# A change to a kernel

A Trainium2 kernel in raw Bass. Each change is traced through the code before it is run; then its result is given, and at the end why.

## The inputs

The reference program's inputs, by name, type and shape:

~~~text
x: float32 [12500, 256]
src: int32 [200000]
dst: int32 [200000]
edge_weight: float32 [200000]
L0_gnn_W: float32 [256, 256]
L0_gnn_b: float32 [256]
L0_gnn_W1: float32 [256, 256]
L0_gnn_b1: float32 [256]
L0_gnn_W2: float32 [256, 256]
L0_gnn_b2: float32 [256]
L0_mix_w_qkv: float32 [256, 768]
L0_mix_b_qkv: float32 [768]
L0_mix_kln_g: float32 [32]
L0_mix_kln_b: float32 [32]
L0_mix_vln_g: float32 [32]
L0_mix_vln_b: float32 [32]
L0_mix_w1: float32 [256, 256]
L0_mix_b1: float32 [256]
L0_mix_w2: float32 [256, 256]
L0_mix_b2: float32 [256]
L0_ffn_gamma: float32 [256]
L0_ffn_beta: float32 [256]
L0_ffn_Wr: float32 [256, 8]
L0_ffn_br: float32 [8]
L0_ffn_W1: float32 [8, 256, 512]
L0_ffn_b1: float32 [8, 512]
L0_ffn_W2: float32 [8, 512, 256]
L0_ffn_b2: float32 [8, 256]
~~~

## The kernel

This version passes the check below. Parts that the changes do not touch are left out, as marked.

~~~python
from contextlib import ExitStack
import concourse.bass as bass
from concourse import mybir
P = 128
N_NODES, D, N_EDGES = 12500, 256, 200000
HEADS, HEADC = 8, 32
N_EXPERTS, HIDDEN = 8, 512
EPS = 1e-5
DC = D // P
HC = HIDDEN // P
BLOCKS = -(-N_NODES // P)
assert BLOCKS % 2 == 0
NODES = BLOCKS * P
PAIRS = BLOCKS // 2
COLS = 16
EDGE_COLS = BLOCKS * COLS
assert EDGE_COLS * P >= N_EDGES
STEP_TILES = 16
STEPS = 104
TILES = STEPS * STEP_TILES
assert TILES >= N_EDGES // P + BLOCKS
SLOTS = COLS + 1
DST_BITS = 14
assert NODES <= 1 << DST_BITS
RING = 4
assert STEPS <= P and STEPS % 2 == 0 and STEPS >= BLOCKS and STEP_TILES % (2 * RING) == 0
HEADS_PER_CHUNK = P // HEADC
# ... lines 28 to 40 stand in the diff
AX = mybir.AxisListType
def start_after(eng, sem, count):
    if not isinstance(count, int) or count > 0:
        eng.wait_ge(sem, count)
class Shared:
    pass
def gps_layer(nc, A, out):
    with ExitStack() as whole:
# ... lines 49 to 51 left out
        def sem(name):
            k.sems.append(nc.alloc_semaphore(name=name))
            return k.sems[-1]
# ... lines 55 to 58 left out
        k.sem, k.phase_done = sem, phase_done
        k.sb = lambda name, shape, dt=F32, ctx=whole: ctx.enter_context(nc.sbuf_tensor(name, shape, dt))
# ... lines 61 to 67 left out
        k.y_rows = nc.dram_tensor("y_rows", [P * X_TILES, D], F32).ap()
        k.iota_row = k.sb("iota_row", [P, P])
        k.ident = k.sb("ident", [P, P])
        k.ones = k.sb("ones", [P, P])
        k.eps = k.sb("eps", [P, 1])
        k.arena = k.sb("arena", [P, 7 * DC * D])
# ... lines 74 to 100 left out
    sb = lambda name, shape, dt=F32: k.sb(name, shape, dt, ctx)
# ... lines 102 to 112 left out
    s.keep = sb("keep", [P, BLOCKS, SLOTS])
    s.onehot = sb("onehot", [P, 2, BLOCKS, SLOTS])
    s.count = sb("count", [P, 2, BLOCKS, SLOTS])
# ... lines 116 to 119 left out
def setup(k, s):
    nc, A = k.nc, k.A
    with ExitStack() as ctx:
        sb = lambda name, shape, dt=F32: k.sb(name, shape, dt, ctx)
# ... lines 124 to 133 left out
        tri = sb("tri", [P, P])
# ... lines 135 to 139 left out
        total_i = sb("total_i", [P, BLOCKS], I32)
        tiles_i = sb("tiles_i", [P, BLOCKS], I32)
        tiles_f = sb("tiles_f", [P, BLOCKS])
        tile_end = sb("tile_end", [P, BLOCKS])
        tile_start = sb("tile_start", [P, BLOCKS])
# ... lines 145 to 159 left out
        prefix_done, wT_ready, wT_copied = k.sem("prefix_done"), k.sem("wT_ready"), k.sem("wT_copied")
# ... lines 161 to 163 left out
        rows = lambda w: w.rearrange("(c p) n -> p c n", p=P)
# ... lines 165 to 348 left out
    ctx = ExitStack()
    with ctx:
        sb = lambda name, shape, dt=F32: k.sb(name, shape, dt, ctx)
# ... lines 352 to 360 left out
        pos = sb("pos", [P, COLS], I32)
        lane = sb("lane", [P, COLS], I32)
# ... lines 363 to 570 left out
def degrees_and_weights(k):
    nc, A = k.nc, k.A
    BUFS = 4
    with ExitStack() as ctx:
        sb = lambda name, shape, dt=F32: k.sb(name, shape, dt, ctx)
# ... lines 576 to 591 left out
        got = [k.sem(f"got{b}") for b in range(BUFS)]
# ... lines 593 to 600 left out
        with nc.Block() as block:
# ... lines 602 to 613 left out
            def _(act):
# ... lines 615 to 617 left out
                for c in range(CHUNKS):
                    act.wait_ge(got[c % BUFS], 16 * (c // BUFS + 1))
                    for t in range(CHUNK):
                        n = c * CHUNK + t
                        act.activation(k.acc[:, n, :], rows_in[:, c % BUFS, t, :], ACT.Copy,
                                       scale=k.dinv[:, n:n + 1]).then_inc(scaled, 1)
            @block.gpsimd
            def _(pool):
                pool.memset(headmask[:, :], 0.0).then_inc(mask_made, 1)
                pool.wait_ge(mask_made, 1)
                for h in range(HEADS_PER_CHUNK):
                    cut = slice(h * HEADC, (h + 1) * HEADC)
                    pool.memset(headmask[cut, cut], 1.0 / N_NODES).then_inc(mask_made, 1)
            @block.vector
            def _(dve):
# ... lines 633 to 639 left out
                dve.tensor_tensor(k.dinv[:, :], inverse[:, :], positive[:, :], ALU.mult).then_inc(dinv_done, 1)
# ... lines 641 to 644 left out
                dve.tensor_scalar(t1[:, :, :], k.vk[:, :, :], hg, None, ALU.mult).then_inc(kv_step, 1)
                dve.tensor_scalar(col[:, :], k.vsum[:, :], hg, None, ALU.mult).then_inc(kv_step, 1)
                dve.tensor_scalar(t3[:, 0, 0:1], hb, float(N_NODES), None, ALU.mult).then_inc(kv_step, 1)
                dve.wait_ge(kv_step, 3)
                dve.scalar_tensor_tensor(out=t2[:, :, :], in0=k.ksum[:, :, :], scalar=hb, in1=t1[:, :, :],
                                         op0=ALU.mult, op1=ALU.add).then_inc(kv_step, 1)
                dve.tensor_scalar(k.vsum[:, :], col[:, :], t3[:, 0, 0:1], None, ALU.add).then_inc(kv_step, 1)
                dve.wait_ge(kv_step, 5)
                for c in range(DC):
                    dve.tensor_tensor(by_head(t1, c), by_head(t2, c), g, ALU.mult).then_inc(kv_step, 1)
                dve.wait_ge(kv_step, 5 + DC)
                for c in range(DC):
                    dve.scalar_tensor_tensor(out=by_head(t3, c), in0=b, scalar=k.vsum[:, c:c + 1], in1=by_head(t1, c),
                                             op0=ALU.mult, op1=ALU.add).then_inc(kv_step, 1)
                dve.wait_ge(kv_step, 5 + 2 * DC)
                dve.wait_ge(mask_made, 1 + HEADS_PER_CHUNK)
                for c in range(DC):
                    dve.tensor_tensor(kvT[:, c, :], t3[:, c, :], headmask[:, :], ALU.mult).then_inc(kvT_done, 1)
# ... lines 663 to 684 left out
def node_phases(k, ctx):
    k.acc = k.sb("acc", [P, BLOCKS, D], F32, ctx)
    degrees_and_weights(k)
    k.phase_done()
# ... lines 689 to 695 stand in the diff
        k.expert_parts = lambda up, down: (
            up[:, 0:DC * HIDDEN].rearrange("p (c n) -> p c n", c=DC), up[:, DC * HIDDEN:UP],
            down[:, 0:HC * D].rearrange("p (c n) -> p c n", c=HC), down[:, HC * D:DOWN])
        k.expert_words = k.sb("expert_words", [P, X_TRIPS], I32, inner)
        k.gb = k.sb("gb", [P, 2, DC], F32, inner)
        k.weights_in = k.nc.alloc_semaphore(name="weights_in")
        k.ids = k.sb("ids", [P, X_TILES + X_UNROLL], I32, inner)
        with ExitStack() as routing:
            k.logits = k.sb("logits", [P, BLOCKS, N_EXPERTS], F32, routing)
# ... lines 705 to 713 left out
def gather_and_mix(k):
    nc, A = k.nc, k.A
    with ExitStack() as ctx:
        sb = lambda name, shape, dt=F32: k.sb(name, shape, dt, ctx)
        recs = sb("recs", [P, TILES + STEP_TILES, 2], I32)
        idx = sb("idx", [P, 2, STEP_TILES], I32)
# ... lines 720 to 722 left out
        rows = sb("rows", [P, STEP_TILES, D])
# ... lines 724 to 733 left out
        recs_in, cleared = k.sem("recs_in"), k.sem("cleared")
        got = [k.sem(f"row_in{t}") for t in range(STEP_TILES)]
        in_x = [k.sem(f"x2_in{h}") for h in range(2)]
        in_xn = [k.sem(f"xn2_in{h}") for h in range(2)]
        part_out = [k.sem(f"part_out{h}") for h in range(2)]
        (idx_done, loci_done, loc_done, ewt_done, pick_done, seg_done, added, xT2_done, xT2_copied, h_done,
         gelu_done, o_done, skip_done, skip2_done, part_done, gather_held) = (
            k.sem(name) for name in ("idx_done loci_done loc_done ewt_done pick_done seg_done added xT2_done xT2_copied h_done "
# ... lines 742 to 747 left out
        with nc.Block() as block:
            @block.sync
            def _(sp):
# ... lines 751 to 754 left out
                with sp.Fori(0, PAIRS) as i:
                    for h in range(2):
# ... lines 757 to 759 left out
                        sp.dma_start(x[:, h:h + 1, :], by_block(A["x"])[:, bass.ds(n + AHEAD, 1), :]).then_inc(in_x[h], 16)
                        sp.dma_start(xn[:, h:h + 1, :],
                                     by_block(k.xn_dram)[:, bass.ds(n + AHEAD, 1), :]).then_inc(in_xn[h], 16)
# ... lines 763 to 770 left out
            def _(pool):
                with pool.Fori(0, STEPS // 2) as i:
                    for h in range(2):
                        pool.wait_ge(idx_done, 2 * i + h + 1)
                        for t in range(STEP_TILES):
                            pool.wait_ge(seg_done, (2 * i + h) * STEP_TILES + t + 1)
                            pool.sem_inc(gather_held, 1)
                            pool.indirect_dma_start(
                                out=rows[:, t, :], out_offset=None, in_=k.table,
                                in_offset=bass.IndirectOffsetOnAxis(idx[:, h, t:t + 1], 0),
                                bounds_check=NODES - 1, oob_is_err=False).then_inc(got[t], 16)
            @block.scalar
            def _(act):
                with act.Fori(0, PAIRS) as i:
                    for h in range(2):
# ... lines 786 to 792 left out
                        for f in range(DC):
                            act.activation(hT[:, f, :], ps_h[:, f * P:(f + 1) * P], ACT.Gelu,
                                           bias=k.mix_c[:, f:f + 1]).then_inc(gelu_done, 1)
# ... lines 796 to 891 left out
def head(k):
# ... lines 893 to 895 left out
    with ExitStack() as ctx:
        sb = lambda name, shape, dt=F32: k.sb(name, shape, dt, ctx)
# ... lines 898 to 920 left out
        def trips(eng, body):
            for i in range(PEELED):
                body(i, [s for s in range(STAGES) if i >= s])
            with eng.Fori(PEELED, PAIRS) as i:
                body(i, range(STAGES))
            for i in range(PAIRS, PAIRS + STAGES - 1):
                body(i, [s for s in range(STAGES) if i - s < PAIRS])
        with nc.Block() as block:
# ... lines 929 to 931 left out
                def body(i, stages):
                    if 2 in stages:
                        j = i - 2
                        sp.wait_ge(xl_done, 2 * j + 2)
                        sp.dma_start(by_block(k.ffn_rows)[:, bass.ds(2 * j, 2), :], xl[:, :, :]).then_inc(rows_out, 16)
                    if 1 in stages:
                        j = i - 1
                        sp.wait_ge(x1_done, j + 1)
                        sp.dma_start(part[:, :, :], by_block(k.part_dram)[:, bass.ds(2 * j + 2, 2), :]).then_inc(in_part, 16)
# ... lines 941 to 944 left out
            def _(act):
# ... lines 946 to 959 left out
                def body(i, stages):
                    if 0 in stages:
                        start_after(act, h7T_done, i)
                        for h in both:
                            act.activation(h7[:, h:h + 1, :], k.acc[:, bass.ds(2 * i + h, 1), :], ACT.Copy,
                                           scale=k.dinv[:, bass.ds(2 * i + h, 1)]).then_inc(h7_done, 1)
                    if 1 in stages:
                        j = i - 1
                        act.wait_ge(hid_done, j + 1)
                        start_after(act, gout_done, j)
                        for f in range(DC):
                            act.activation(rT[:, f, :], halves(ps_h)[:, f, :], ACT.Relu,
                                           bias=k.gcn_c[:, f:f + 1]).then_inc(relu_done, 1)
                    if 2 in stages:
                        j = i - 2
                        act.wait_ge(mv_done, 2 * j + 2)
                        start_after(act, rstd_done, j)
                        act.activation(std[:, :], mv[:, :, 1], ACT.Sqrt, bias=eps2[:, :], scale=1.0 + EPS).then_inc(std_done, 1)
                    if 3 in stages:
                        j = i - 3
                        act.wait_ge(f_done, j + 1)
                        start_after(act, lg_done, j)
                        for c in range(DC):
                            act.activation(fT[:, c, :], halves(ps_f)[:, c, :], ACT.Identity, scale=k.gb[:, 0, c:c + 1],
                                           bias=k.gb[:, 1, c:c + 1]).then_inc(fT_copied, 1)
                    if 0 in stages:
                        act.wait_ge(h7T_done, i + 1)
                        start_after(act, hid_done, i)
                        act.activation(hT[:, :, :], halves(ps_T), ACT.Copy).then_inc(h7T_copied, 1)
                trips(act, body)
            @block.vector
            def _(dve):
                dve.memset(eps2[:, :], EPS * EPS).then_inc(eps2_made, 1)
                dve.wait_ge(consts_in, 64)
                def body(i, stages):
                    if 2 in stages:
                        j = i - 2
                        dve.wait_ge(x1_done, j + 1)
                        dve.sem_inc(held, 1)
                        for h in both:
                            dve.bn_stats(stats[:, h, :], k.acc[:, bass.ds(2 * j + h, 1), :][:, 0, :]).then_inc(stats_done, 1)
                        dve.wait_ge(stats_done, 2 * j + 2)
                        dve.sem_inc(held, 1)
                        for h in both:
                            dve.bn_aggr(mv[:, h, :], stats[:, h, :]).then_inc(mv_done, 1)
                        dve.wait_ge(std_done, j + 1)
                        dve.reciprocal(rstd[:, :], std[:, :]).then_inc(rstd_done, 1)
                        start_after(dve, rows_out, 16 * j)
                        start_after(dve, f_done, j)
                        dve.wait_ge(rstd_done, j + 1)
                        for h in both:
                            dve.tensor_scalar(xl[:, h:h + 1, :], k.acc[:, bass.ds(2 * j + h, 1), :], mv[:, h, 0:1],
                                              rstd[:, h:h + 1], ALU.subtract, ALU.mult).then_inc(xl_done, 1)
                    if 3 in stages:
                        j = i - 3
                        dve.wait_ge(lg_done, j + 1)
                        dve.tensor_tensor(k.logits[:, bass.ds(2 * j, 2), :],
                                          ps_l[:, 0:2 * N_EXPERTS].rearrange("p (h e) -> p h e", h=2),
                                          br[:, :].unsqueeze(1).to_broadcast([P, 2, N_EXPERTS]), ALU.add).then_inc(lgb_done, 1)
                    if 1 in stages:
                        j = i - 1
                        dve.wait_ge(gout_done, j + 1)
                        dve.wait_ge(in_part, 16 * (j + 1))
                        dve.tensor_tensor(k.acc[:, bass.ds(2 * j, 2), :], halves(ps_o), part[:, :, :], ALU.add).then_inc(x1_done, 1)
                trips(dve, body)
            @block.tensor
            def _(pe):
                pe.wait_ge(consts_in, 64)
                def turn(bank, rows):
# ... lines 1029 to 1032 left out
                def body(i, stages):
# ... lines 1034 to 1042 left out
                    if 3 in stages:
# ... lines 1044 to 1046 left out
                        turn(ps_f, xl).then_inc(f_done, 1)
                    if 0 in stages:
                        pe.wait_ge(h7_done, 2 * i + 2)
                        start_after(pe, h7T_copied, i)
                        turn(ps_T, h7).then_inc(h7T_done, 1)
# ... lines 1052 to 1060 left out
                    if 3 in stages:
# ... lines 1062 to 1064 left out
                        for h in both:
                            for c in range(DC):
                                last = pe.matmul(ps_l[:, h * N_EXPERTS:(h + 1) * N_EXPERTS], fT[:, c, h * P:(h + 1) * P],
                                                 wr[:, c, :], start=(c == 0), stop=(c == DC - 1))
                        last.then_inc(lg_done, 1)
                trips(pe, body)
def route(k):
    nc = k.nc
    with ExitStack() as ctx:
        sb = lambda name, shape, dt=F32: k.sb(name, shape, dt, ctx)
        rev = sb("rev", [P, N_EXPERTS])
# ... lines 1076 to 1098 stand in the diff
        tile_e = sb("tile_e", [P, X_TILES + X_UNROLL])
        word = sb("word4", [P, X_TRIPS])
        row_id = sb("row_id", [P, BLOCKS], I32)
# ... lines 1102 to 1120 stand in the diff
        with nc.Block() as block:
            @block.scalar
# ... lines 1123 to 1128 stand in the diff
                pool.memset(keep[:, :, 1:], 1.0).then_inc(made, 1)
                pool.memset(keep[:, :, 0:1], 0.0).then_inc(made, 1)
                pool.iota(tile_no_i[:, :], pattern=[[1, X_TILES + X_UNROLL]], base=0, channel_multiplier=0).then_inc(made, 1)
                pool.iota(row_id[:, :], pattern=[[P, BLOCKS]], base=0, channel_multiplier=1).then_inc(made, 1)
                pool.wait_ge(tri_made, 1)
                pool.affine_select(out=tri[:, :], in_=tri[:, :], compare_op=ALU.is_gt, fill=0.0,
                                   base=0, pattern=[[1, P]], channel_multiplier=-1).then_inc(made, 1)
            @block.vector
            def _(dve):
                steps = [0]
                def after_last(op):
                    op.then_inc(step, 1)
                    steps[0] += 1
                    dve.wait_ge(step, steps[0])
                after_last(dve.tensor_scalar(rev[:, :], k.iota_row[:, 0:N_EXPERTS], -1.0, float(N_EXPERTS), ALU.mult, ALU.add))
                rev_all = rev[:, :].unsqueeze(1).to_broadcast(shape)
                for j in range(TOP):
                    after_last(dve.tensor_reduce(best[:, j, :], logits, AX.X, ALU.max))
# ... lines 1147 to 1156 stand in the diff
                                       ALU.add).then_inc(counted, 1)
                dve.wait_ge(e2_done, 1)
                after_last(dve.tensor_scalar(den[:, :], e2[:, :], 1.0, None, ALU.add))
# ... lines 1160 to 1176 stand in the diff
                dve.tensor_copy(ident_no, row_id[:, :]).then_inc(routed, 1)
                dve.tensor_copy(tile_no, tile_no_i[:, :]).then_inc(routed, 1)
# ... lines 1179 to 1225 stand in the diff
    with ExitStack() as ctx:
        sb = lambda name, shape, dt=F32: k.sb(name, shape, dt, ctx)
        spans = iter(range(0, k.arena.shape[1], D))
        def room(slots, columns):
            taken = [next(spans) for _ in range(slots * columns // D)]
            return k.arena[:, taken[0]:taken[0] + slots * columns].rearrange("p (s n) -> p s n", s=slots)
        xrow = room(X_UNROLL, D)
# ... lines 1233 to 1242 stand in the diff
        (idx_done, x_done, xT_copied, up_copied, down_copied, hid_done, gelu_done, down_done, y_done,
         held) = (
            k.sem("tile_" + name) for name in (
                "idx_done x_done xT_copied up_copied down_copied hid_done gelu_done down_done y_done "
# ... lines 1247 to 1262 stand in the diff
                def body(t, u, i):
                    sp.wait_ge(y_done, t + 1)
                    sp.dma_start(k.y_rows[bass.ds(t * P, P), :], y[:, u % 2, :]).then_inc(y_out[u % 2], 16)
                trips(sp, body)
                for j in range(2):
                    sp.wait_ge(y_out[j], 16 * X_TILES // 2)
            @block.gpsimd
            def _(pool):
                def body(t, u, i):
                    pool.wait_ge(idx_done, t + 1)
                    pool.sem_inc(held, 1)
# ... lines 1274 to 1280 stand in the diff
                    act.wait_ge(x_done, t + 1)
                    start_after(act, hid_done, t - 1)
                    for c in range(DC):
                        act.activation(xT[:, slot, c * P:(c + 1) * P], ps_x[slot][:, c * P:(c + 1) * P], ACT.Identity,
                                       scale=k.gb[:, 0, c:c + 1], bias=k.gb[:, 1, c:c + 1]).then_inc(xT_copied, 1)
                transposed(0, 0)
                def body(t, u, i):
                    slot = u % 2
                    if not (isinstance(t, int) and t + 1 == X_TILES):
                        transposed(t + 1, 1 - slot)
                    act.wait_ge(hid_done, t + 1)
                    start_after(act, down_done, t - 1)
                    for c in range(HC):
                        act.activation(hT[:, slot, c * P:(c + 1) * P], ps_h[slot][:, c * P:(c + 1) * P], ACT.Gelu,
                                       bias=parts[slot][1][:, c:c + 1]).then_inc(gelu_done, 1)
                trips(act, body)
            @block.vector
            def _(dve):
                for u in range(X_UNROLL):
                    dve.tensor_copy(idx[:, u:u + 1], ids[:, u:u + 1]).then_inc(idx_done, 1)
                dve.wait_ge(k.weights_in, 16 * N_WEIGHTS)
                def finish(t, slot, uses):
# ... lines 1303 to 1315 stand in the diff
                    start_after(dve, gelu_done, HC * t)
                    dve.tensor_copy(up_now[:, 1 - slot:2 - slot, :], k.up_all[:, bass.ds(e[1], 1), :]).then_inc(up_copied, 1)
                    dve.wait_ge(x_done, t + 1)
# ... lines 1319 to 1325 stand in the diff
                def turn(t, u, i):
                    pe.wait_ge(got[u], 16 * (i + 1))
                    start_after(pe, xT_copied, DC * (t - 1))
                    for c in range(DC):
                        last = pe.transpose(ps_x[u % 2][:, c * P:(c + 1) * P], xrow[:, u, c * P:(c + 1) * P], k.ident[:, :])
                    last.then_inc(x_done, 1)
                def down(t, slot):
# ... lines 1333 to 1335 left out
                    for c in range(HC):
                        last = pe.matmul(ps_y[slot][:, 0:D], hT[:, slot, c * P:(c + 1) * P], parts[slot][2][:, c, :],
                                         start=(c == 0), stop=(c == HC - 1))
                    last.then_inc(down_done, 1)
                turn(0, 0, 0)
                def body(t, u, i):
                    slot = u % 2
                    if not (isinstance(t, int) and t + 1 == X_TILES):
                        turn(t + 1, (u + 1) % X_UNROLL, i + (u + 1) // X_UNROLL)
                    pe.wait_ge(xT_copied, DC * t + DC)
                    pe.wait_ge(up_copied, t + 1)
                    start_after(pe, gelu_done, HC * (t - 1))
                    for c in range(HC):
                        for d in range(DC):
                            last = pe.matmul(ps_h[slot][:, c * P:(c + 1) * P], parts[slot][0][:, d, c * P:(c + 1) * P],
                                             xT[:, slot, d * P:(d + 1) * P], start=(d == 0), stop=(d == DC - 1))
                    last.then_inc(hid_done, 1)
                    if not (isinstance(t, int) and t == 0):
                        down(t - 1, 1 - slot)
                trips(pe, body)
                down(X_TILES - 1, (X_TILES - 1) % 2)
def combine(k):
    nc = k.nc
    with ExitStack() as ctx:
        sb = lambda name, shape, dt=F32: k.sb(name, shape, dt, ctx)
        idx = sb("idx6", [P, 2, TOP, CHUNK], I32)
        rows = sb("rows6", [P, 2, TOP, CHUNK, D])
        got = [k.sem(f"y_in{h}") for h in range(2)]
# ... lines 1364 to 1412 stand in the diff
    "kln_b": "L0_mix_kln_b", "vln_g": "L0_mix_vln_g", "vln_b": "L0_mix_vln_b", "mix_w1": "L0_mix_w1",
    "mix_b1": "L0_mix_b1", "mix_w2": "L0_mix_w2", "mix_b2": "L0_mix_b2", "gamma": "L0_ffn_gamma",
    "beta": "L0_ffn_beta", "Wr": "L0_ffn_Wr", "br": "L0_ffn_br", "W1": "L0_ffn_W1", "b1": "L0_ffn_b1",
    "W2": "L0_ffn_W2", "b2": "L0_ffn_b2",
# ... lines 1417 to 1440 left out
~~~

## The check

Each version is built for the chip and then run in the instruction-level simulator with its race detector on. The run must end, and the outputs must be finite and agree with the reference within bounds. A version can fail by a data race, a semaphore race, a deadlock, NaN or inf, wrong values, a read of memory that it has not written, or a refusal by the build. The simulator fills memory that was never written with NaN and refuses most reads of bytes that still belong to an earlier tile.

## Change 1, to the kernel above

~~~diff
--- before.py
+++ after.py
@@ -28,13 +28,19 @@
 AHEAD = 2
 TOP = 2
 X_UNROLL = 4
-X_TILES = -(-(BLOCKS * TOP + N_EXPERTS - 1) // X_UNROLL) * X_UNROLL
+HALVES = 2
+HALF = BLOCKS // HALVES
+GROUPS = HALVES * N_EXPERTS
+HALF_TILES = HALF * TOP + N_EXPERTS - 1
+X_TILES = -(-(BLOCKS * TOP + GROUPS - 1) // X_UNROLL) * X_UNROLL
 X_TRIPS = X_TILES // X_UNROLL
 UP = DC * HIDDEN + HC
 DOWN = HC * D + D
 CHUNK = 7
 CHUNKS = BLOCKS // CHUNK
 assert CHUNKS * CHUNK == BLOCKS and CHUNKS % 2 == 0
+HALF_CHUNKS = HALF // CHUNK
+assert HALF_CHUNKS * CHUNK == HALF and HALF_CHUNKS % 2 == 1
 F32, I32, BF16 = mybir.dt.float32, mybir.dt.int32, mybir.dt.bfloat16
 ALU = mybir.AluOpType
 ACT = mybir.ActivationFunctionType
@@ -689,7 +695,7 @@
     gather_and_mix(k)
     k.phase_done()
     k.gate_w = k.sb("gate_w", [P, TOP, BLOCKS], F32, ctx)
-    k.pos = k.sb("pos4", [P, TOP, BLOCKS], I32, ctx)
+    k.pos = k.sb("pos4", [P, HALVES, TOP, HALF], I32, ctx)
     with ExitStack() as inner:
         k.up_all = k.sb("up_all", [P, N_EXPERTS, UP], F32, inner)
         k.down_all = k.sb("down_all", [P, N_EXPERTS, DOWN], F32, inner)
@@ -1076,23 +1082,25 @@
         best = sb("best", [P, TOP, BLOCKS])
         first = sb("first", [P, BLOCKS])
         score = sb("score", [P, BLOCKS, N_EXPERTS])
-        hit = sb("hit", [P, N_EXPERTS, TOP, BLOCKS])
+        hit = sb("hit", [P, GROUPS, TOP, HALF])
         gap = sb("gap", [P, BLOCKS])
         e2, den = gap, first
         tri = sb("tri4", [P, P])
         flat = lambda t: t.rearrange("p e i -> p (e i)")
         hit_flat = hit[:, :, :, :].rearrange("p e j b -> p (e j b)")
-        SLOT = 2 * TOP
-        size = N_EXPERTS * TOP * BLOCKS
-        keep, count = (k.arena[:, n * size:(n + 1) * size].rearrange("p (e i) -> p e i", e=N_EXPERTS) for n in range(2))
+        SLOT = HALVES * TOP
+        LANES_BY_ACT = [f * TOP for f in range(HALVES)]
+        LANES_BY_DVE = [slot for slot in range(SLOT) if slot not in LANES_BY_ACT]
+        size = GROUPS * TOP * HALF
+        keep, count = (k.arena[:, n * size:(n + 1) * size].rearrange("p (e i) -> p e i", e=GROUPS) for n in range(2))
         rest = k.arena[:, 2 * size:]
         place, tile_no = rest[:, 0:TOP * BLOCKS], rest[:, TOP * BLOCKS:TOP * BLOCKS + X_TILES + X_UNROLL]
-        total_i = sb("total4_i", [P, N_EXPERTS], I32)
-        tiles_i = sb("tiles4_i", [P, N_EXPERTS], I32)
-        tiles = sb("tiles4", [P, N_EXPERTS])
-        tile_end = sb("tile4_end", [P, N_EXPERTS])
-        tile_start = sb("tile4_start", [P, N_EXPERTS])
-        base = sb("base4", [P, N_EXPERTS])
+        total_i = sb("total4_i", [P, GROUPS], I32)
+        tiles_i = sb("tiles4_i", [P, GROUPS], I32)
+        tiles = sb("tiles4", [P, GROUPS])
+        tile_end = sb("tile4_end", [P, GROUPS])
+        tile_start = sb("tile4_start", [P, GROUPS])
+        base = sb("base4", [P, GROUPS])
         lane_i = place.bitcast(I32)
         tile_i = sb("tile4", [P, TOP * BLOCKS], I32)
         tile_no_i = sb("tile_no_i", [P, X_TILES + X_UNROLL], I32)
@@ -1102,19 +1110,23 @@
         spare = flat(keep)
         lane, tile, ident_no = (spare[:, n * 256:n * 256 + w] for n, w in enumerate((TOP * BLOCKS, TOP * BLOCKS, BLOCKS)))
         zeros = spare[:, 768:768 + X_TILES]
+        minus_lane = spare[:, 1024:1024 + TOP * BLOCKS]
+        distance = spare[:, 1280:1280 + HALVES * P].rearrange("p (m n) -> p m n", m=HALVES)
         at_lane = hit_flat[:, 0:SLOT * P].rearrange("p (s n) -> p s n", s=SLOT)
         at_tile = hit_flat[:, SLOT * P:SLOT * (P + X_TILES)].rearrange("p (s n) -> p s n", s=SLOT)
         ps_n = k.ps("ps4_n", [P, 512], ctx)
         ps_id = k.ps("ps4_id", [P, 512], ctx)
         (step, gap_done, e2_done, tri_made, made, counted, prefix_done, routed, lane_made, tile_made, placed,
-         all_placed, zeros_made) = (
+         all_placed, zeros_made, lanes_ready, distance_made, act_made) = (
             k.sem("route_" + name) for name in (
                 "step gap_done e2_done tri_made made counted prefix_done routed lane_made tile_made placed "
-                "all_placed zeros_made").split())
+                "all_placed zeros_made lanes_ready distance_made act_made").split())
         shape = [P, BLOCKS, N_EXPERTS]
         per_row = lambda t: t.unsqueeze(2).to_broadcast(shape)
-        by_row = lambda j: hit[:, :, j, :].rearrange("p e b -> p b e")
-        by_expert = lambda t: t[:, :].unsqueeze(2).to_broadcast([P, N_EXPERTS, TOP * BLOCKS])
+        of_half = lambda t, f: t[:, f * HALF:(f + 1) * HALF, :]
+        by_row = lambda f, j: hit[:, f * N_EXPERTS:(f + 1) * N_EXPERTS, j, :].rearrange("p e b -> p b e")
+        by_group = lambda t: t[:, :].unsqueeze(2).to_broadcast([P, GROUPS, TOP * HALF])
+        SPANS = ((0, HALF_TILES), (HALF * TOP, X_TILES))
         hits = hit[:, :, :, :].rearrange("p e j b -> p e (j b)")
         logits = k.logits[:, :, :]
         LOWEST = -3.0e38
@@ -1123,6 +1135,16 @@
             def _(act):
                 act.wait_ge(gap_done, 1)
                 act.activation(e2[:, :], gap[:, :], ACT.Exp).then_inc(e2_done, 1)
+                act.wait_ge(lanes_ready, 1)
+                with act.Fori(0, HALF) as i:
+                    for m, slot in enumerate(LANES_BY_ACT):
+                        f, j = divmod(slot, TOP)
+                        act.activation(distance[:, m, :], k.iota_row[:, :], ACT.Abs,
+                                       bias=minus_lane[:, bass.ds(f * TOP * HALF + j * HALF + i, 1)]).then_inc(distance_made, 1)
+                        act.wait_ge(placed, SLOT * i + slot + 1)
+                        act.wait_ge(distance_made, len(LANES_BY_ACT) * i + m + 1)
+                        act.activation(at_lane[:, slot, :], distance[:, m, :], ACT.Relu, scale=-1.0,
+                                       bias=k.ones[:, 0:1]).then_inc(act_made, 1)
             @block.gpsimd
             def _(pool):
                 pool.memset(tri[:, :], 1.0).then_inc(tri_made, 1)
@@ -1147,10 +1169,11 @@
                     after_last(dve.tensor_tensor(score[:, :, :], logits, per_row(best[:, j, :]), ALU.is_equal))
                     after_last(dve.tensor_tensor(score[:, :, :], score[:, :, :], rev_all, ALU.mult))
                     after_last(dve.tensor_reduce(first[:, :], score[:, :, :], AX.X, ALU.max))
-                    after_last(dve.tensor_tensor(by_row(j), rev_all, per_row(first[:, :]), ALU.is_equal))
-                    if j + 1 < TOP:
-                        after_last(dve.scalar_tensor_tensor(out=logits, in0=by_row(j), scalar=LOWEST, in1=logits,
-                                                            op0=ALU.mult, op1=ALU.add))
+                    for f in range(HALVES):
+                        after_last(dve.tensor_tensor(by_row(f, j), of_half(rev_all, f), of_half(per_row(first[:, :]), f), ALU.is_equal))
+                        if j + 1 < TOP:
+                            after_last(dve.scalar_tensor_tensor(out=of_half(logits, f), in0=by_row(f, j), scalar=LOWEST,
+                                                                in1=of_half(logits, f), op0=ALU.mult, op1=ALU.add))
                 dve.tensor_tensor(gap[:, :], best[:, 1, :], best[:, 0, :], ALU.subtract).then_inc(gap_done, 1)
                 dve.wait_ge(made, 5)
                 dve.tensor_tensor_scan(flat(count[:, :, :]), flat(keep[:, :, :]), flat(hits), 0.0, ALU.mult,
@@ -1160,17 +1183,20 @@
                 after_last(dve.reciprocal(k.gate_w[:, 0, :], den[:, :]))
                 after_last(dve.tensor_tensor(k.gate_w[:, 1, :], k.gate_w[:, 0, :], e2[:, :], ALU.mult))
                 dve.wait_ge(prefix_done, 1)
-                after_last(dve.tensor_scalar(total_i[:, :], ps_n[:, N_EXPERTS:2 * N_EXPERTS], float(P - 1), None, ALU.add))
+                after_last(dve.tensor_scalar(total_i[:, :], ps_n[:, GROUPS:2 * GROUPS], float(P - 1), None, ALU.add))
                 after_last(dve.tensor_scalar(tiles_i[:, :], total_i[:, :], 7, None, ALU.arith_shift_right))
                 after_last(dve.tensor_copy(tiles[:, :], tiles_i[:, :]))
-                after_last(dve.tensor_tensor_scan(tile_end[:, :], k.ones[:, 0:N_EXPERTS], tiles[:, :], 0.0, ALU.mult, ALU.add))
+                after_last(dve.tensor_tensor_scan(tile_end[:, :], k.ones[:, 0:GROUPS], tiles[:, :], 0.0, ALU.mult, ALU.add))
                 after_last(dve.tensor_tensor(tile_start[:, :], tile_end[:, :], tiles[:, :], ALU.subtract))
                 after_last(dve.scalar_tensor_tensor(out=base[:, :], in0=tile_start[:, :], scalar=float(P),
-                                                    in1=ps_n[:, 0:N_EXPERTS], op0=ALU.mult, op1=ALU.add))
-                after_last(dve.tensor_tensor(count[:, :, :], count[:, :, :], by_expert(base), ALU.add))
+                                                    in1=ps_n[:, 0:GROUPS], op0=ALU.mult, op1=ALU.add))
+                after_last(dve.tensor_tensor(count[:, :, :], count[:, :, :], by_group(base), ALU.add))
                 after_last(dve.tensor_tensor(count[:, :, :], count[:, :, :], hits, ALU.mult))
-                after_last(dve.tensor_reduce(place, count[:, :, :].rearrange("p e i -> p i e"), AX.X, ALU.add))
-                pos = k.pos[:, :, :].rearrange("p j b -> p (j b)")
+                for f in range(HALVES):
+                    after_last(dve.tensor_reduce(place[:, f * TOP * HALF:(f + 1) * TOP * HALF],
+                                                 count[:, f * N_EXPERTS:(f + 1) * N_EXPERTS, :].rearrange("p e i -> p i e"),
+                                                 AX.X, ALU.add))
+                pos = k.pos[:, :, :, :].rearrange("p f j b -> p (f j b)")
                 after_last(dve.tensor_scalar(pos, place, -1.0, None, ALU.add))
                 dve.tensor_scalar(lane_i, pos, P - 1, None, ALU.bitwise_and).then_inc(routed, 1)
                 dve.tensor_scalar(tile_i[:, :], pos, 7, None, ALU.logical_shift_right).then_inc(routed, 1)
@@ -1179,47 +1205,59 @@
                 dve.memset(zeros, 0.0).then_inc(zeros_made, 1)
                 dve.wait_ge(routed, 4)
                 after_last(dve.tensor_copy(lane, lane_i))
+                dve.tensor_scalar(minus_lane, lane, -1.0, None, ALU.mult).then_inc(lanes_ready, 1)
                 after_last(dve.tensor_copy(tile, tile_i[:, :]))
-                with dve.Fori(0, PAIRS) as i:
-                    for h in range(2):
+                with dve.Fori(0, HALF) as i:
+                    for f in range(HALVES):
+                        number = ident_no[:, bass.ds(f * HALF + i, 1)]
                         for j in range(TOP):
-                            slot = h * TOP + j
-                            n = j * BLOCKS + 2 * i + h
+                            slot = f * TOP + j
+                            n = f * TOP * HALF + j * HALF + i
                             dve.wait_ge(placed, SLOT * i + slot + 1)
-                            dve.tensor_scalar(at_lane[:, slot, :], k.iota_row[:, :], lane[:, bass.ds(n, 1)],
-                                              ident_no[:, bass.ds(2 * i + h, 1)], ALU.is_equal, ALU.mult).then_inc(lane_made, 1)
-                            dve.tensor_scalar(at_tile[:, slot, :], tile_no[:, 0:X_TILES], tile[:, bass.ds(n, 1)], None,
-                                              ALU.is_equal).then_inc(tile_made, 1)
+                            start, end = SPANS[f]
+                            if slot in LANES_BY_ACT:
+                                dve.tensor_scalar(at_tile[:, slot, 0:end - start], tile_no[:, start:end], tile[:, bass.ds(n, 1)],
+                                                  number, ALU.is_equal, ALU.mult).then_inc(tile_made, 1)
+                            else:
+                                dve.tensor_scalar(at_lane[:, slot, :], k.iota_row[:, :], lane[:, bass.ds(n, 1)],
+                                                  number, ALU.is_equal, ALU.mult).then_inc(lane_made, 1)
+                                dve.tensor_scalar(at_tile[:, slot, 0:end - start], tile_no[:, start:end], tile[:, bass.ds(n, 1)],
+                                                  None, ALU.is_equal).then_inc(tile_made, 1)
                 dve.memset(k.ids[:, X_TILES:], 0).then_inc(routed, 1)
                 dve.wait_ge(all_placed, 1)
                 after_last(dve.tensor_copy(k.ids[:, 0:X_TILES], ps_id[:, 0:X_TILES]))
                 after_last(dve.tensor_scalar(tile_e[:, :], tile_no, tile_start[:, 1:2], None, ALU.is_ge))
-                for e in range(2, N_EXPERTS):
+                for e in range(2, GROUPS):
                     after_last(dve.scalar_tensor_tensor(out=tile_e[:, :], in0=tile_no, scalar=tile_start[:, e:e + 1],
                                                         in1=tile_e[:, :], op0=ALU.is_ge, op1=ALU.add))
                 of = lambda u: tile_e[:, u:u + X_TILES].rearrange("p (i u) -> p i u", u=X_UNROLL)[:, :, 0]
                 after_last(dve.tensor_copy(word[:, :], of(0)))
                 for u in range(1, X_UNROLL + 1):
-                    after_last(dve.scalar_tensor_tensor(out=word[:, :], in0=of(u), scalar=float(N_EXPERTS ** u),
+                    after_last(dve.scalar_tensor_tensor(out=word[:, :], in0=of(u), scalar=float(GROUPS ** u),
                                                         in1=word[:, :], op0=ALU.mult, op1=ALU.add))
                 after_last(dve.tensor_copy(k.expert_words[:, :], word[:, :]))
             @block.tensor
             def _(pe):
                 pe.wait_ge(counted, 1)
                 pe.wait_ge(made, 5)
-                last = count[:, :, TOP * BLOCKS - 1]
-                pe.matmul(ps_n[:, 0:N_EXPERTS], tri[:, :], last, start=True, stop=True)
-                pe.matmul(ps_n[:, N_EXPERTS:2 * N_EXPERTS], k.ones[:, :], last, start=True, stop=True).then_inc(prefix_done, 1)
+                last = count[:, :, TOP * HALF - 1]
+                pe.matmul(ps_n[:, 0:GROUPS], tri[:, :], last, start=True, stop=True)
+                pe.matmul(ps_n[:, GROUPS:2 * GROUPS], k.ones[:, :], last, start=True, stop=True).then_inc(prefix_done, 1)
                 pe.wait_ge(zeros_made, 1)
                 ids = ps_id[:, 0:X_TILES]
                 pe.matmul(ids, zeros[:, 0:P], zeros, start=True, stop=False, skip_group_check=True)
                 pe.sem_inc(placed, SLOT)
-                with pe.Fori(0, PAIRS) as i:
+                by_act = len(LANES_BY_ACT)
+                with pe.Fori(0, HALF) as i:
                     for slot in range(SLOT):
-                        pe.wait_ge(lane_made, SLOT * i + slot + 1)
+                        start, end = SPANS[slot // TOP]
+                        if slot in LANES_BY_ACT:
+                            pe.wait_ge(act_made, by_act * i + LANES_BY_ACT.index(slot) + 1)
+                        else:
+                            pe.wait_ge(lane_made, (SLOT - by_act) * i + LANES_BY_DVE.index(slot) + 1)
                         pe.wait_ge(tile_made, SLOT * i + slot + 1)
-                        pe.matmul(ids, at_lane[:, slot, :], at_tile[:, slot, :], start=False, stop=False,
-                                  skip_group_check=True).then_inc(placed, 1)
+                        pe.matmul(ids[:, start:end], at_lane[:, slot, :], at_tile[:, slot, 0:end - start], start=False,
+                                  stop=False, skip_group_check=True).then_inc(placed, 1)
                 pe.matmul(ids, zeros[:, 0:P], zeros, start=False, stop=True, skip_group_check=True).then_inc(all_placed, 1)
 def experts(k):
     nc, A = k.nc, k.A
@@ -1233,10 +1271,12 @@
         xT = room(2, DC * P)
         hT = room(2, HC * P)
         y = room(2, D)
+        back = room(TOP, D)
         up_now = sb("up_now", [P, 2, UP])
         down_now = sb("down_now", [P, 2, DOWN])
         ids = k.ids
         idx = sb("idx5", [P, X_UNROLL], I32)
+        back_idx = sb("back_idx", [P, TOP], I32)
         ps_x = [k.ps(f"ps5_x{j}", [P, 512], ctx) for j in range(2)]
         ps_h = [k.ps(f"ps5_h{j}", [P, 512], ctx) for j in range(2)]
         ps_y = [k.ps(f"ps5_y{j}", [P, 512], ctx) for j in range(2)]
@@ -1247,16 +1287,34 @@
                 "held").split())
         got = [k.sem(f"xrow_in{u}") for u in range(X_UNROLL)]
         y_out = [k.sem(f"y_out{j}") for j in range(2)]
+        back_in = [k.sem(f"back_in{j}") for j in range(TOP)]
+        back_idx_done, back_added = k.sem("back_idx_done"), k.sem("back_added")
         parts = [k.expert_parts(up_now[:, j, :], down_now[:, j, :]) for j in range(2)]
         N_WEIGHTS = 4 * N_EXPERTS
-        def trips(eng, body):
+        GROUP_BITS = GROUPS.bit_length() - 1
+        assert 1 << GROUP_BITS == GROUPS
+        BACK_FROM = X_TRIPS - (HALF + 1) // 2
+        STORED = (HALF_TILES + 1) // 2
+        assert 2 * STORED <= (BACK_FROM - 1) * X_UNROLL and X_UNROLL == 2 * TOP
+        def trips(eng, body, back=None, before_back=None):
+            def beside(c, u, block, tail):
+                if back:
+                    back(c, u % TOP, block, tail)
             for u in range(X_UNROLL):
                 body(u, u, 0)
-            with eng.Fori(1, X_TRIPS - 1) as i:
+            with eng.Fori(1, BACK_FROM) as i:
                 for u in range(X_UNROLL):
                     body(X_UNROLL * i + u, u, i)
+            if before_back:
+                before_back()
+            with eng.Fori(BACK_FROM, X_TRIPS - 1) as i:
+                for u in range(X_UNROLL):
+                    body(X_UNROLL * i + u, u, i)
+                    beside(X_UNROLL * (i - BACK_FROM) + u, u, 2 * (i - BACK_FROM) + u // TOP, False)
             for u in range(X_UNROLL):
                 body(X_TILES - X_UNROLL + u, u, X_TRIPS - 1)
+                if u < TOP:
+                    beside((HALF - 1) * TOP + u, u, HALF - 1, True)
         with nc.Block() as block:
             @block.sync
             def _(sp):
@@ -1274,7 +1332,16 @@
                     pool.indirect_dma_start(out=xrow[:, u, :], out_offset=None, in_=k.ffn_rows,
                                             in_offset=bass.IndirectOffsetOnAxis(idx[:, u:u + 1], 0),
                                             bounds_check=NODES - 1, oob_is_err=False).then_inc(got[u], 16)
-                trips(pool, body)
+                def before_back():
+                    for j in range(2):
+                        pool.wait_ge(y_out[j], 16 * STORED)
+                def gather_back(c, j, block, tail):
+                    pool.wait_ge(back_idx_done, c + 1)
+                    pool.sem_inc(held, 1)
+                    pool.indirect_dma_start(out=back[:, j, :], out_offset=None, in_=k.y_rows[0:HALF_TILES * P, :],
+                                            in_offset=bass.IndirectOffsetOnAxis(back_idx[:, j:j + 1], 0),
+                                            bounds_check=HALF_TILES * P - 1, oob_is_err=False).then_inc(back_in[j], 16)
+                trips(pool, body, gather_back, before_back)
             @block.scalar
             def _(act):
                 def transposed(t, slot):
@@ -1303,13 +1370,13 @@
                     dve.wait_ge(down_done, t + 1)
                     start_after(dve, y_out[slot], 16 * uses)
                     dve.tensor_tensor(y[:, slot, :], ps_y[slot][:, 0:D], parts[slot][3], ALU.add).then_inc(y_done, 1)
-                expert = [dve.snap(dve.value_load(k.expert_words[0:1, 0:1]) & (N_EXPERTS - 1), min_val=0, max_val=N_EXPERTS - 1)]
+                expert = [dve.snap(dve.value_load(k.expert_words[0:1, 0:1]) & (N_EXPERTS - 1))]
                 dve.tensor_copy(up_now[:, 0:1, :], k.up_all[:, bass.ds(expert[0], 1), :]).then_inc(up_copied, 1)
                 def body(t, u, i):
                     slot = u % 2
                     if u == 0:
                         k.word = dve.value_load(k.expert_words[0:1, bass.ds(i, 1)])
-                    e = [dve.snap((k.word >> (3 * v)) & (N_EXPERTS - 1), min_val=0, max_val=N_EXPERTS - 1) for v in (u, u + 1)]
+                    e = [dve.snap((k.word >> (GROUP_BITS * v)) & (N_EXPERTS - 1)) for v in (u, u + 1)]
                     start_after(dve, y_done, t - 1)
                     start_after(dve, down_done, t - 1)
                     dve.tensor_copy(down_now[:, slot:slot + 1, :], k.down_all[:, bass.ds(e[0], 1), :]).then_inc(down_copied, 1)
@@ -1319,7 +1386,20 @@
                     dve.tensor_copy(idx[:, u:u + 1], ids[:, bass.ds(t + X_UNROLL, 1)]).then_inc(idx_done, 1)
                     if not (isinstance(t, int) and t == 0):
                         finish(t - 1, 1 - slot, 2 * i + (u - 1) // 2 if u > 0 else 2 * i - 1)
-                trips(dve, body)
+                def back_indices(j, block):
+                    dve.tensor_copy(back_idx[:, j:j + 1], k.pos[:, 0, j, bass.ds(block, 1)]).then_inc(back_idx_done, 1)
+                def before_back():
+                    for j in range(TOP):
+                        back_indices(j, 0)
+                def add_back(c, j, block, tail):
+                    dve.wait_ge(back_in[j], 16 * (block + 1))
+                    start_after(dve, back_added, c)
+                    here = k.acc[:, bass.ds(block, 1), :]
+                    dve.scalar_tensor_tensor(out=here, in0=back[:, j:j + 1, :], scalar=k.gate_w[:, j, bass.ds(block, 1)],
+                                             in1=here, op0=ALU.mult, op1=ALU.add).then_inc(back_added, 1)
+                    if not tail:
+                        back_indices(j, block + 1)
+                trips(dve, body, add_back, before_back)
                 finish(X_TILES - 1, (X_TILES - 1) % 2, X_TILES // 2 - 1)
             @block.tensor
             def _(pe):
@@ -1364,49 +1444,60 @@
         idx_done, added, out_done, held = (k.sem("combine_" + n) for n in "idx_done added out_done held".split())
         out_v = k.out.rearrange("(t p) d -> p t d", p=P)
         OPS = TOP * CHUNK
+        def chunks(eng, body):
+            with eng.Fori(0, HALF_CHUNKS // 2) as turn:
+                for h in range(2):
+                    body(2 * turn + h, h, turn)
+            body(HALF_CHUNKS - 1, 0, HALF_CHUNKS // 2)
         with nc.Block() as block:
             @block.sync
             def _(sp):
-                with sp.Fori(0, CHUNKS) as c:
+                sp.dma_start(out_v[:, 0:HALF, :], k.acc[:, 0:HALF, :]).then_inc(out_done, 16)
+                def body(c, h, turn):
                     sp.wait_ge(added, OPS * (c + 1))
-                    sp.dma_start(out_v[:, bass.ds(c * CHUNK, CHUNK), :], k.acc[:, bass.ds(c * CHUNK, CHUNK), :]).then_inc(out_done, 16)
-                sp.wait_ge(out_done, 16 * CHUNKS)
+                    cut = bass.ds(HALF + c * CHUNK, CHUNK)
+                    sp.dma_start(out_v[:, cut, :], k.acc[:, cut, :]).then_inc(out_done, 16)
+                chunks(sp, body)
+                sp.wait_ge(out_done, 16 * (1 + HALF_CHUNKS))
             @block.gpsimd
             def _(pool):
-                with pool.Fori(0, CHUNKS // 2) as i:
-                    for h in range(2):
-                        pool.wait_ge(idx_done, 2 * i + h + 1)
-                        pool.sem_inc(held, 1)
-                        for j in range(TOP):
-                            for b in range(CHUNK):
-                                pool.indirect_dma_start(
-                                    out=rows[:, h, j, b, :], out_offset=None, in_=k.y_rows,
-                                    in_offset=bass.IndirectOffsetOnAxis(idx[:, h, j, b:b + 1], 0),
-                                    bounds_check=P * X_TILES - 1, oob_is_err=False).then_inc(got[h], 16)
+                def body(c, h, turn):
+                    pool.wait_ge(idx_done, c + 1)
+                    pool.sem_inc(held, 1)
+                    for j in range(TOP):
+                        for b in range(CHUNK):
+                            pool.indirect_dma_start(
+                                out=rows[:, h, j, b, :], out_offset=None, in_=k.y_rows,
+                                in_offset=bass.IndirectOffsetOnAxis(idx[:, h, j, b:b + 1], 0),
+                                bounds_check=P * X_TILES - 1, oob_is_err=False).then_inc(got[h], 16)
+                chunks(pool, body)
             @block.vector
             def _(dve):
                 def indices(h, c):
-                    dve.tensor_copy(idx[:, h, :, :], k.pos[:, :, bass.ds(c * CHUNK, CHUNK)]).then_inc(idx_done, 1)
-                def add(h, c, turn):
+                    dve.tensor_copy(idx[:, h, :, :], k.pos[:, 1, :, bass.ds(c * CHUNK, CHUNK)]).then_inc(idx_done, 1)
+                def add(c, h, turn):
                     dve.wait_ge(got[h], 16 * OPS * (turn + 1))
                     for j in range(TOP):
                         if j > 0:
                             dve.wait_ge(added, OPS * c + CHUNK * j)
                         for b in range(CHUNK):
-                            n = c * CHUNK + b
+                            n = HALF + c * CHUNK + b
                             here = k.acc[:, bass.ds(n, 1), :]
                             dve.scalar_tensor_tensor(out=here, in0=rows[:, h, j, b:b + 1, :],
                                                      scalar=k.gate_w[:, j, bass.ds(n, 1)], in1=here, op0=ALU.mult,
                                                      op1=ALU.add).then_inc(added, 1)
+                def add_and_go_on(c, h, turn):
+                    add(c, h, turn)
+                    dve.wait_ge(added, OPS * (c + 1))
+                    indices(h, c + 2)
                 for h in range(2):
                     indices(h, h)
-                with dve.Fori(0, CHUNKS // 2 - 1) as i:
+                with dve.Fori(0, HALF_CHUNKS // 2 - 1) as turn:
                     for h in range(2):
-                        add(h, 2 * i + h, i)
-                        dve.wait_ge(added, OPS * (2 * i + h + 1))
-                        indices(h, 2 * i + h + 2)
-                for h in range(2):
-                    add(h, CHUNKS - 2 + h, CHUNKS // 2 - 1)
+                        add_and_go_on(2 * turn + h, h, turn)
+                add_and_go_on(HALF_CHUNKS - 3, 0, HALF_CHUNKS // 2 - 1)
+                add(HALF_CHUNKS - 2, 1, HALF_CHUNKS // 2 - 1)
+                add(HALF_CHUNKS - 1, 0, HALF_CHUNKS // 2)
 _NAMES = {
     "gnn_W": "L0_gnn_W", "gnn_b": "L0_gnn_b", "gnn_W1": "L0_gnn_W1", "gnn_b1": "L0_gnn_b1", "gnn_W2": "L0_gnn_W2",
     "gnn_b2": "L0_gnn_b2", "w_qkv": "L0_mix_w_qkv", "b_qkv": "L0_mix_b_qkv", "kln_g": "L0_mix_kln_g",
~~~

### Trace

**1. Hunks in order.**
- Constants: BLOCKS=98, HALF=49, GROUPS=16, HALF_TILES=105, X_TILES=212 (was 204), X_TRIPS=53, HALF_CHUNKS=7.
- `k.pos` becomes [P,2,2,49].
- `route`: `hit`, `keep`, `count` regrouped. `minus_lane` and `distance` are added in `spare`, with semaphores `lanes_ready`, `distance_made`, `act_made`. ACT builds `at_lane` slots 0 and 2, and matmuls use the column spans (0,105) and (98,212).
- Expert words: radix 16 instead of 8.
- `experts`: `back`, `back_idx`, `back_in`, `back_idx_done`, `back_added`. The trip loop is split at BACK_FROM, and `snap` loses its bounds.
- `combine`: only blocks 49..97 are gathered. The first half is stored at once.

**2. Does the arena hold the views?** It has 7*2*256 = 3584 columns. `size` is 16*98 = 1568, so `rest` has 448 and needs 196+212+4 = 412. In `spare`, lane ends at 196, tile at 452, ident_no at 610, zeros at 980, minus_lane at 1220 and distance at 1536, all disjoint and below 1568. `at_lane` plus `at_tile` take 4*(128+212) = 1360 of 1568. In `experts`, D-sized pieces are xrow 4, xT 2, hT 4, y 2, back 2 = 14, exactly the 14 that `spans` yields. Closed.

**3. Grouping.** `by_row(f, j)` writes groups 8f..8f+7 with 49 blocks, so every element of `hit` is written. The logits update for f=0 touches only its half, and `score` and `first` were complete before it. `last` is column 97. `ps_n` uses columns 0:16 and 16:32, two single matmuls on disjoint columns, so clearing written-bits harms nothing. `place` has order (f j b), as `pos` does.

**4. Can a tile fall outside its span?** Half 0 has 49*128*2 = 12544 entries. Eight rounded groups give at most floor((12544+8*127)/128) = 105 tiles and at least 98. Half 1 thus starts at 98 or later and ends by floor((25088+16*127)/128) = 211 < 212. Both spans cover their tiles. The opening matmul with zeros covers all 212 columns, so later `start=False` matmuls add on set bits; the PSUM page of the Trainium skill describes that rule. Closed.

**5. ACT lanes.** Abs gives |n-lane|, then Relu with scale -1 and bias 1 gives exactly 1 or 0. The number moves to `at_tile` for these slots, so the product is unchanged. `lanes_ready` comes from the op writing `minus_lane`, after `lane` completed through `after_last`. The region of `distance` was last read by the scan, whose completion reaches DVE by `counted`, PE and `prefix_done`.

Counts: at i=0 slots 0 and 2 wait placed>=1 and 3, met by `sem_inc(placed, 4)`. At i=24 they wait 97 and 99, the matmuls of trip 23 on those slots. At i=48, 193 and 195. PE waits act_made 2i+1 and 2i+2, lane_made 2i+1 and 2i+2, tile_made 4i+slot+1; producers issue in that order. Final lane_made is 98 and tile_made 196.

**6. Does Abs of trip i+1 overwrite `distance` under Relu of trip i?** Before Abs(i+1, m=0), ACT waited `distance_made` 2i+2, made by Abs(i, m=1), issued behind Relu(i, m=0). Before Abs(i+1, m=1) it waited for Abs(i+1, m=0), issued behind Relu(i, m=1). The skill page on TensorE calls ACT and DVE queues strict FIFO. The read-after-write Abs to Relu has its own wait. No fault follows.

**7. Words.** `tile_e` reaches 15. Five digits of 4 bits give at most 1048575, below 2^24, so fp32 is exact. Shift by 4*v and mask 7 turns group f*8+e into e. `tile_e` has 216 columns and `of(4)` ends at 216. Can `snap` without bounds be refused? The mask by 7 itself limits the value to 0..7; how the builder derives it is not printed. This stays a small risk.

**8. Back gathers.** BACK_FROM = 53-25 = 28 and STORED = 53. The assert holds: 106 <= 108, and 4 = 2*2. The main loop runs i=28..51, c=0..95, block 0..47; the tail gives c=96,97, block 48. All 49 blocks are covered, and c = 2*block+j.

Are the rows stored? Pool waits y_out[j] >= 848, the 53rd store of each parity, tiles 0..105. DVE's `start_after(dve, y_out[slot], 16 * uses)` keeps one store per slot in flight, so a later DMA cannot fill the count. The gathered slice is tiles 0..104; later stores go to 106 and above. No DRAM overlap.

**9. Can Pool and DVE block each other?** At `before_back` Pool has gathered through tile 111, enough for tile 105. Then Pool issues 112, back 0, 113, back 1, 114, back 2. Back 2 waits back_idx_done>=3, from `add_back` 0 behind DVE body(112). That body's finish(111) needs PE down(111), behind turn(113), already gathered. For c=50, back 50 needs `add_back` 48 behind body(160), whose PE side needs tile 161; Pool has issued 162. In the tail, back 97 needs count 98, and DVE made 2+96 = 98. No cycle.

**10. Is `back[:, j]` overwritten while read?** Gather c+2 waits back_idx_done c+3, incremented by the copy issued behind the accumulating add c. `start_after(dve, back_added, c)` covers only the previous add. So the read is covered only through DVE order: copy completion must imply the earlier read is over. `combine` waits explicitly (`added`) in the analogous place. The printed `head` relies on a like order: `mv` is rewritten by bn_aggr after a wait on `x1_done`, from an op issued behind the xl op reading `mv`. FIFO reading supports it, although that example stays within one engine. `back_idx[:, j]` is rewritten only after back_in[j], so the gather has finished with it. The acc read-after-write between j=0 and j=1 has the `back_added` wait. This is the riskiest access.

**11. Combine.** `chunks` gives c=0..5 with h=c%2, then c=6, h=0, turn 3. DVE makes indices 0,1, then 2..5 in the loop, 6 in `add_and_go_on(4, 0, 2)`, then adds 5 and 6. got[0] reaches 224*4 and got[1] 224*3, as waited. The final out_done is 16*8 = 128. The early DMA reads acc blocks 0..48 while DVE writes 49..97. Their final adds belong to the previous phase; `phase_done` is not printed around `experts`, so that boundary rests on unprinted code.

**12. Weighing.** Shapes, spans, counts and the Pool/DVE cycle all close. The riskiest new access is the refill of `back[:, j]`, closed by the `back_idx_done` increment behind the add on DVE's FIFO. If it does not satisfy the detector, a data race would be the failure; the unbounded `snap` is a lesser build risk. The forecast is a pass.

Verdict before the run: it passes the check (chance of passing: 77 in 100).

### Result

The version passed the check.

## Why change 1 passed

A near version deadlocked:

~~~text
DeadlockException: Deadlock detected!
simulate(): machine quiescent with 5 timeline(s) still parked — deadlock:
  Core 0: DVE waits for PE, PE waits for PL, PL waits for SP, SP waits for DVE.
  The program has branches, so an instruction said to be still to come may never run.
  Core 0: DVE is stuck at I-7315 (FusedRegOps, just before kernel.py:1372): tile_down_done (Sem108) is 110 and must be >= 111. PE I-6046 (Matmult, kernel.py:1417) adds 1 on each pass of its loop, and PE is stuck in that loop at I-6117; 12 more instructions would add to it.
[cut]
~~~

From that version to this one:

~~~diff
--- before.py
+++ after.py
@@ -1295,6 +1295,6 @@
         assert 1 << GROUP_BITS == GROUPS
         BACK_FROM = X_TRIPS - (HALF + 1) // 2
-        STORED = BACK_FROM * X_UNROLL // 2
-        assert 2 * STORED >= HALF_TILES and X_UNROLL == 2 * TOP
+        STORED = (HALF_TILES + 1) // 2
+        assert 2 * STORED <= (BACK_FROM - 1) * X_UNROLL and X_UNROLL == 2 * TOP
         def trips(eng, body, back=None, before_back=None):
             def beside(c, u, block, tail):
~~~

The easiest break is Pool's pause in `before_back`, `pool.wait_ge(y_out[j], 16 * STORED)`: the stores it awaits depend on gathers that Pool itself issues.

BACK_FROM is 28, so Pool has gathered tiles 0..111. PE issues `turn(t + 1, ...)` before `down(t - 1, 1 - slot)`, so down(n) stands behind turn(n+2). With 111 as the last gathered tile, PE can finish only down(109), and stores can cover only tiles 0..109: 55 per parity, `y_out` 880.

The near version had STORED = 28*4//2 = 56, a wait for 896, tiles 0..111. PE therefore parked at turn(112), which needs Pool's next gather. The message shows this: `tile_down_done` "is 110 and must be >= 111", DVE in finish(110), then PE waits for Pool, Pool for SP, and SP for DVE.

The passing line `STORED = (HALF_TILES + 1) // 2` gives 53, a wait for 848. Store 105 needs turn(107), already gathered. It still covers tiles 0..104, all that `k.y_rows[0:HALF_TILES * P, :]` can read. The assert 106 <= 108 keeps the count below the reachable 110; the old assert, 112 >= 105, checked coverage only.

The deciding rule, that a wait may not need work queued behind it on the same engine, comes from the code's order and the message.

The trace in hindsight. Step 9 decided it: gathers through tile 111 suffice for the stores through 105 that step 8 counted. It states "enough for tile 105" without the two-tile lookahead, which makes the need tile 107; the conclusion holds. 

Step 12 ranked the `back[:, j]` refill as riskiest, while the near version broke at the `y_out` pause.

The pass settles that the build takes `snap` without bounds (step 7) and that the simulator's detector accepts the refill (step 10); it settles nothing about the chip there. Step 11 left the boundary before `combine` to unprinted code, and the run reported no race at it.

To carry over. When a change makes a gather queue pause for stores that its own gathers feed, count both bounds: the awaited stores must cover every row read later, and, with the consumers' lookahead added, must need no gather queued behind the pause.
